# A change to a kernel

A Trainium2 kernel in raw Bass. Each change is traced through the code before it is run; then its result is given, and at the end why.

## The inputs

From the reference program:

~~~python
kernel_name = 'mk_sandwich_d1_jaxref_r8_f81cf0'
~~~

The reference program's inputs, by name, type and shape:

~~~text
L0_attn_u: float32 [16, 256, 256]
L0_attn_W_in: float32 [4640, 256]
L0_attn_z_bias: float32 [256]
L0_attn_conv_w: float32 [4352, 4]
L0_attn_conv_b: float32 [4352]
L0_attn_D: float32 [32]
L0_attn_rms_w: float32 [256]
L0_attn_W_out: float32 [256, 256]
L0_ffn_Wg: float32 [2, 256]
L0_ffn_W0a: float32 [512, 256]
L0_ffn_b0a: float32 [512]
L0_ffn_W0b: float32 [256, 512]
L0_ffn_b0b: float32 [256]
L0_ffn_W1a: float32 [512, 256]
L0_ffn_b1a: float32 [512]
L0_ffn_W1b: float32 [256, 512]
L0_ffn_b1b: float32 [256]
~~~

## The kernel

This version passes the check below. Parts that the changes do not touch are left out, as marked.

~~~python
from contextlib import ExitStack
import concourse.bass as bass
import numpy as np
from concourse import mybir
F32 = mybir.dt.float32
F32R = mybir.dt.float32r
BF16 = mybir.dt.bfloat16
ALU = mybir.AluOpType
ACT = mybir.ActivationFunctionType
P = 128
BATCH, SEQ, DM = 16, 256, 256
HEADS, NSTATE, HDIM, TAPS = 32, 64, 8, 4
PAIRS = BATCH // 2
TOK = 2 * SEQ
NBC = TOK // P
KT = DM // P
XT = HEADS * HDIM // P
NT = HEADS * NSTATE // P
TILES = XT + 2 * NT
QUADS, QH, QT = 4, 8, 8
SLOTS = 2 * NT
# ... lines 22 to 24 left out
EPS = 1e-5
LAG = 11
STEP = 4
# ... lines 28 to 51 stand in the diff
            jobs.append(f"ST{q}{tag}")
    if not first:
        if n == 15:
# ... lines 55 to 71 stand in the diff
    upto = -(s[:, None] <= s[None, :]).astype(np.float32)
    beyond = -(s[:, None] > s[None, :]).astype(np.float32)
    mats = np.stack([ident, upto, beyond], axis=1).reshape(P, 3 * P)
    pick = np.zeros((HPT, QH, NBC, P), np.float32)
    for part in range(3):
        for k in range(QH):
            pick[part * QH + k, k] = -1.0
# ... lines 79 to 85 left out
def mamba_block(nc, u, w_tiles, w_za, z_bias, conv_w, conv_b, d_skip, rms_w, w_out, mats, pick, marks, cs_dram, x1_dram):
    with ExitStack() as ctx:
# ... lines 88 to 96 left out
        bc = sb("bc", [P, 2 * QT, TOK])
        xT = sb("xT", [P, XT, TOK])
        u_in = sb("u_in", [P, NBC, DM])
        u_norm = sb("u_norm", [P, NBC, DM])
        xh_hi, xh_lo = sb("xh_hi", [P, KT, TOK], F32R), sb("xh_lo", [P, KT, TOK], F32R)
# ... lines 102 to 109 left out
        yT_hi, yT_lo = sb("yT_hi", [P, KT, TOK], F32R), sb("yT_lo", [P, KT, TOK], F32R)
# ... lines 111 to 117 left out
        cs_rest = sb("cs_rest", [HEADS, TOK])
        cs_parts = sb("cs_parts", [HEADS, 3, TOK], BF16)
# ... lines 120 to 128 left out
        ve, rstd = sb("ve", [P, NBC]), sb("rstd", [P, NBC])
# ... lines 130 to 136 left out
        p_t = [ps("p_t0"), ps("p_t1")]
        s_const, s_wld, s_wo = sem("s_const"), [sem("s_wld0"), sem("s_wld1")], sem("s_wo")
        s_wsplit, s_small = sem("s_wsplit"), sem("s_small")
        s_init, s_pick = sem("s_init"), sem("s_pick")
        s_u = sem("s_u")
        s_ln, s_lnpow = sem("s_ln"), sem("s_lnpow")
        s_tfull, s_tdone = sem("s_tfull"), sem("s_tdone")
        s_tc = sem("s_tc")
        s_proj = sem("s_proj")
        s_tap3 = sem("s_tap3")
        s_tap2, s_tap1, s_tap0 = sem("s_tap2"), sem("s_tap1"), sem("s_tap0")
        s_silu = sem("s_silu")
        s_xsilu, s_zsilu = sem("s_xsilu"), sem("s_zsilu")
        s_abs, s_sp1, s_sp2, s_sp = sem("s_abs"), sem("s_sp1"), sem("s_sp2"), sem("s_sp")
        s_parts = sem("s_parts")
# ... lines 152 to 154 left out
        s_g, s_m, s_y = sem("s_g"), sem("s_m"), sem("s_y")
        s_xdec, s_xskip = sem("s_xdec"), sem("s_xskip")
        s_yoff = sem("s_yoff")
        s_yev = sem("s_yev")
        s_yg, s_sq, s_ms, s_rms, s_yn = sem("s_yg"), sem("s_sq"), sem("s_ms"), sem("s_rms"), sem("s_yn")
        s_ln2, s_ln2pow, s_x1, s_x1out, s_ures = sem("s_ln2"), sem("s_ln2pow"), sem("s_x1"), sem("s_x1out"), sem("s_ures")
        s_xn2, s_held = sem("s_xn2"), sem("s_held")
        u_p = u.rearrange("(i b) (c p) d -> i p (b c) d", b=2, p=P)
        x1_p = x1_dram.rearrange("i (k p) d -> i p k d", p=P)
        def of_pass(t, i):
# ... lines 165 to 190 stand in the diff
        stage = bc[:, :, :].rearrange("p a b -> p (a b)")
        block = ctx.enter_context(nc.Block())
        @block.sync
        def _(sp_):
            w_src = w_tiles.rearrange("(k p) n -> p k n", p=P)
            sp_.dma_start(u_in[:], of_pass(u_p, 0)).then_inc(s_u, 16)
            sp_.dma_start(mats_sb[:], mats).then_inc(s_const, 16)
            sp_.dma_start(cw[:], conv_w).then_inc(s_const, 16)
            sp_.dma_start(cb[:], conv_b).then_inc(s_const, 16)
            sp_.dma_start(zb[:], z_bias.rearrange("(o n) -> o n", o=1).broadcast_to([P, DM])).then_inc(s_const, 16)
            sp_.dma_start(dsk[:], d_skip.rearrange("(o n) -> o n", o=1).broadcast_to([P, HEADS])).then_inc(s_const, 16)
            sp_.dma_start(rw[:], rms_w).then_inc(s_const, 16)
            sp_.dma_start(u_res[:, 0:2, :].rearrange("p a b -> p (a b)"),
                          w_out.rearrange("(k p) n -> p k n", p=P)).then_inc(s_wo, 16)
            sp_.dma_start(z_silu[:, 0:3, :].rearrange("p a b -> p (a b)")[:, 0:KT * ZA],
                          w_za.rearrange("(k p) n -> p k n", p=P)).then_inc(s_wo, 16)
            for c in range(4):
                if c >= 2:
                    sp_.wait_ge(s_wsplit, 2 * (c - 1))
                sp_.dma_start(stage[:, (c % 2) * WQ:(c % 2 + 1) * WQ],
# ... lines 211 to 219 stand in the diff
                    sp_.wait_ge(s_dmov[0], i * 32)
                    sp_.wait_ge(s_dmov[1], i * 32)
                sp_.dma_start(cs_dram.rearrange("a h n -> h a n"), cs_parts[:]).then_inc(s_csst, 16)
                sp_.wait_ge(s_csst, i * 16 + 16)
                sp_.sem_inc(s_held, 1)
                if not first:
                    sp_.wait_ge(s_d, i * SLOTS)
                else:
                    sp_.wait_ge(s_pick, 48)
                for part in range(3):
                    sp_.dma_start(d_stat[part * QH:(part + 1) * QH],
                                  cs_dram[part].rearrange("(q k) n -> k q n", k=QH)).then_inc(s_dstat, 16)
                for q in range(QUADS):
                    if q == 2 and not first:
                        residual(i - 1, i)
                    if q >= 2 or not first:
                        sp_.wait_ge(s_d, i * SLOTS + QH * (q - 1))
                    sp_.dma_start(d_mov[CSL:CSL + 3, q % 2],
                                  cs_dram[:, q * QH:(q + 1) * QH, :]).then_inc(s_dmov[q % 2], 16)
                    if q == 2 and not first:
                        store(i - 1)
            def residual(i, body):
                sp_.wait_ge(s_zsilu, body + 1)
                sp_.dma_start(u_res[:], of_pass(u_p, i)).then_inc(s_ures, 16)
            def store(i):
                sp_.wait_ge(s_x1, i + 1)
                sp_.dma_start(of_pass(x1_p, i), o_sb[:]).then_inc(s_x1out, 16)
            sp_.sem_inc(s_x1out, 16)
# ... lines 248 to 250 left out
            residual(PAIRS - 1, PAIRS - 1)
            store(PAIRS - 1)
            sp_.wait_ge(s_x1out, 16 * (PAIRS + 1))
        @block.tensor
        def _(pe):
            def split3(out, a, a2, b, b2, k, last, start=None):
                for m, (x, y) in enumerate(((a, b), (a, b2), (a2, b))):
# ... lines 258 to 271 stand in the diff
            def project(i, m):
# ... lines 273 to 279 stand in the diff
                r.then_inc(s_proj, 1)
            def project_za(i, c):
                t = open_job(f"ZA{c}", i)
                for k in range(KT):
                    cols = slice(c * P, (c + 1) * P)
                    r = split3(t[:, 0:ZA], xh_hi[:, k, cols], xh_lo[:, k, cols], za_hi[:, k], za_lo[:, k], k, k == KT - 1)
                r.then_inc(s_tfull, 1)
            def cumsums(i):
                t = open_job("CST", i)
                pe.wait_ge(s_sp, i + 1)
# ... lines 290 to 295 stand in the diff
                                         start=True, stop=True)
                r.then_inc(s_tfull, 1)
            def x_transposes(i):
                pe.wait_ge(s_xsilu, i + 1)
                for x in range(XT):
                    t = open_job(f"XT{x}", i)
                    for c in range(NBC):
                        r = nc.tensor.transpose(t[:, c * P:(c + 1) * P], xT[:, x, c * P:(c + 1) * P], ident)
                    r.then_inc(s_tfull, 1)
            def decay_exponents(i, g):
                q, k = g // QH, g % QH
                if not (isinstance(i, int) and i == 0 and g == 0):
                    pe.wait_ge(s_exp, i * SLOTS + g)
                if k == 0:
                    pe.wait_ge(s_dmov[q % 2], i * 32 + 16 * (q // 2 + 1))
                    if q == 0:
                        pe.wait_ge(s_dstat, i * 48 + 48)
                for c in range(NBC):
                    r = nc.tensor.matmul(p_d[:, c * P:(c + 1) * P], d_stat[:, q, c * P:(c + 1) * P],
                                         d_mov[:, q % 2, k, c * P:(c + 1) * P], start=True, stop=True)
# ... lines 316 to 323 stand in the diff
                tb = tile_of(q * QT + 2 * (k // 2))
                for c in range(NBC):
                    r = nc.tensor.matmul(p_g[g % 2][:, c * P:(c + 1) * P], bc[rows, tb, c * P:(c + 1) * P],
                                         bc[rows, tb + 1, c * P:(c + 1) * P], start=True, stop=True)
                r.then_inc(s_g, 1)
            def mix_x(i, g):
                q, k = g // QH, g % QH
                pe.wait_ge(s_m, i * SLOTS + g + 1)
                if k == 0 and not (isinstance(i, int) and i == 0 and q == 0):
                    pe.wait_ge(s_yev, i * 12 + 3 * q)
                if g == 0:
                    pe.wait_ge(s_tdone, job("XT1", i) + 1)
                for c in range(NBC):
                    r = nc.tensor.matmul(p_y[:, c * 64 + k * HDIM:c * 64 + (k + 1) * HDIM],
                                         mixed[:, g % NM, c * P:(c + 1) * P],
                                         x_tok[:, c, g * HDIM:(g + 1) * HDIM], start=True, stop=True)
# ... lines 340 to 345 stand in the diff
                        r = nc.tensor.transpose(t[:, (2 * j + b) * P:(2 * j + b + 1) * P],
                                                bc[:, tb, 2 * b * P:(2 * b + 1) * P], ident)
                r.then_inc(s_tfull, 1)
            def chunk_states(i, q, body, tag):
                t = open_job(f"ST{q}{tag}", body)
                pe.wait_ge(s_tdone, job(f"BT{q}1{tag}", body) + 1)
                pe.wait_ge(s_xdec, i + 1)
                for j in range(4):
                    for b in range(2):
                        a = (j % 2) * 2 + b
                        at = (2 * j + b) * 2 * HDIM
# ... lines 357 to 359 left out
                r.then_inc(s_tfull, 1)
            def y_from_state(i, q, body, tag):
                pe.wait_ge(s_tdone, job(f"ST{q}{tag}", body) + 1)
                for j in range(4):
                    for b in range(2):
                        tc_ = tile_of(q * QT + 2 * j + 1)
                        at = 256 + b * 64 + 2 * j * HDIM
                        r = nc.tensor.matmul(p_y[:, at:at + 2 * HDIM], bc[:, tc_, (2 * b + 1) * P:(2 * b + 2) * P],
                                             states[:, j, b, :], start=True, stop=True)
                r.then_inc(s_yoff, 1)
            def y_transposes(i, body):
                pe.wait_ge(s_yn, i * 4 + 4)
                for k in range(KT):
# ... lines 373 to 375 left out
                    r.then_inc(s_tfull, 1)
            def project_out(i, h, body):
                t = open_job(f"OP{h}-", body)
                pe.wait_ge(s_tdone, job("YT1-", body) + 1)
                for j in range(2):
                    for k in range(KT):
                        cols = slice((2 * h + j) * P, (2 * h + j + 1) * P)
                        r = split3(t[:, j * DM:(j + 1) * DM], yT_hi[:, k, cols], yT_lo[:, k, cols],
# ... lines 384 to 400 stand in the diff
                    x_transposes(i)
                if now:
                    if u in (0, 1):
                        b_transposes(ii, q, u, i, tag)
                    if u == 3:
                        chunk_states(ii, q, i, tag)
                    if u == 4:
# ... lines 408 to 429 stand in the diff
            with pe.Fori(1, PAIRS) as i:
                one_pass(i)
            for n in range(LAG + 1):
                attend(n, PAIRS, tail=True)
            y_transposes(PAIRS - 1, PAIRS)
            project_out(PAIRS - 1, 0, PAIRS)
# ... lines 436 to 472 stand in the diff
                if isinstance(i, int):
                    act.wait_ge(s_small, 2)
                else:
                    act.wait_ge(s_yg, i)
                nc.scalar.activation(z_silu[:].rearrange("p a b -> p (a b)"), z_raw[:].rearrange("p a b -> p (a b)"),
                                     ACT.Silu).then_inc(s_zsilu, 1)
# ... lines 479 to 485 left out
            def exp_cs(i):
                act.wait_ge(s_tdone, job("CSK", i) + 1)
# ... lines 488 to 492 left out
            def decays(i, g):
                act.wait_ge(s_d, i * SLOTS + g + 1)
                if not (isinstance(i, int) and i == 0 and g < NL):
                    act.wait_ge(s_m, i * SLOTS + g - NL + 1)
# ... lines 497 to 527 stand in the diff
                        squares(i - 1)
# ... lines 529 to 538 stand in the diff
            pool.memset(mhalf[:], -0.5).then_inc(s_init, 1)
            pool.memset(states[:].rearrange("p a b c -> p (a b c)"), 0.0).then_inc(s_init, 1)
# ... lines 541 to 544 left out
            def causal(i, g):
                pool.wait_ge(s_exp, i * SLOTS + g + 1)
                pool.sem_inc(s_held, 1)
                v = decay[:, g % NL].rearrange("p (c l) -> p c l", c=NBC)
                pool.affine_select(out=v, in_=v, compare_op=ALU.is_ge, fill=0.0, base=0,
                                   pattern=[[0, NBC], [1, P]], channel_multiplier=-1).then_inc(s_mask, 1)
            def pow_of(out, src, done, ready, value, i):
                pool.wait_ge(ready, value)
                pool.tensor_tensor(out, src, mhalf[:], ALU.pow).then_inc(done, 1)
            def x_scaled(i):
                pool.wait_ge(s_tdone, job("XT1", i) + 1)
# ... lines 556 to 564 left out
                for c in range(NBC):
                    pool.tensor_tensor(x_skip[:, c].rearrange("p (h d) -> p h d", d=HDIM),
                                       x_tok[:, c].rearrange("p (h d) -> p h d", d=HDIM),
                                       dsk[:].unsqueeze(2).broadcast_to([P, HEADS, HDIM]), ALU.mult)\
# ... lines 569 to 591 stand in the diff
        def _(dve):
            def split_weights(c):
# ... lines 594 to 598 left out
                nc.vector.tensor_tensor(w_lo[:, c // 2, cols], raw, w_hi[:, c // 2, cols].bitcast(F32),
                                        ALU.subtract).then_inc(s_wsplit, 1)
            def split_small():
                dve.wait_ge(s_const, 16 * 6)
# ... lines 603 to 608 left out
                za = z_silu[:, 0:3, :].rearrange("p a b -> p (a b)")[:, 0:KT * ZA]
                nc.vector.tensor_copy(za_hi[:].rearrange("p a b -> p (a b)"), za).then_inc(s_tc, 1)
                dve.wait_ge(s_tc, 4)
                nc.vector.tensor_tensor(wo_lo[:].rearrange("p a b -> p (a b)"), o_sb[:, 0:2].rearrange("p a b -> p (a b)"),
                                        wo_hi[:].rearrange("p a b -> p (a b)").bitcast(F32), ALU.subtract).then_inc(s_small, 1)
# ... lines 614 to 650 stand in the diff
                    dve.wait_ge(s_zsilu, i)
                nc.vector.tensor_tensor(z_raw[:, c], t[:, 0:DM], zb[:], ALU.add)
                nc.vector.tensor_copy(a_log[:, c], t[:, DM:ZA]).then_inc(s_tdone, 1)
            def flat(t):
                return t[:].rearrange("p a b -> p (a b)")
            def abs_a(i):
                dve.wait_ge(s_tdone, job("ZA3", i) + 1)
                nc.vector.scalar_tensor_tensor(out=flat(a_abs), in0=flat(a_log), scalar=-1.0, in1=flat(a_log),
                                               op0=ALU.mult, op1=ALU.max).then_inc(s_abs, 1)
            def softplus_sum(i):
                dve.wait_ge(s_sp2, i + 1)
                if not isinstance(i, int):
                    dve.wait_ge(s_tfull, jobs_before(i))
                nc.vector.scalar_tensor_tensor(out=flat(sp), in0=flat(a_log), scalar=0.0, in1=flat(a_abs),
                                               op0=ALU.max, op1=ALU.add).then_inc(s_sp, 1)
            def take_cs(i):
                t = take("CST", i)
                if not isinstance(i, int):
                    dve.wait_ge(s_csst, i * 16)
# ... lines 670 to 683 stand in the diff
                    t = take(f"XT{x}", i)
                    if not isinstance(i, int) and x == 0:
                        dve.wait_ge(s_y, i * SLOTS)
                        dve.wait_ge(s_xskip, i * 5)
                    nc.vector.tensor_copy(x_tok[:, :, x * P:(x + 1) * P],
                                          t[:].rearrange("p (c n) -> p c n", c=NBC)).then_inc(s_tdone, 1)
            def take_b(i, q, h, body, tag):
                t = take(f"BT{q}{h}{tag}", body)
                nc.vector.tensor_copy(b_tok[:, h], t[:]).then_inc(s_tdone, 1)
            def take_states(i, q, body, tag):
                t = take(f"ST{q}{tag}", body)
                if not (isinstance(i, int) and i == 0 and q == 0):
                    dve.wait_ge(s_yoff, i * QUADS + q)
                for e in range(2):
                    rows = slice(e * NSTATE, (e + 1) * NSTATE)
                    cols = slice(e * HDIM, (e + 1) * HDIM)
                    r = nc.vector.tensor_copy(states[rows, :, :, cols].rearrange("p a b c -> p (a b) c"),
                                              t[rows, 0:16 * HDIM].rearrange("p (a c) -> p a c", c=2 * HDIM)[:, :, cols])
# ... lines 702 to 708 stand in the diff
                dve.wait_ge(before, i * TILES + m + 1)
                nc.vector.scalar_tensor_tensor(out=d3[:, :, shift:], in0=src[:, :, :SEQ - shift], scalar=cw[:, m, w:w + 1],
                                               in1=d3[:, :, shift:], op0=ALU.mult, op1=ALU.add).then_inc(done, 1)
            def mix(i, g):
                dve.wait_ge(s_mask, i * SLOTS + g + 1)
                dve.wait_ge(s_g, i * SLOTS + g + 1)
                if not (isinstance(i, int) and i == 0 and g < NM):
                    dve.wait_ge(s_y, i * SLOTS + g - NM + 1)
                nc.vector.tensor_tensor(mixed[:, g % NM], p_g[g % 2][:], decay[:, g % NL], ALU.mult).then_inc(s_m, 1)
            def take_y(i, q):
                dve.wait_ge(s_y, i * SLOTS + (q + 1) * QH)
                dve.wait_ge(s_yoff, i * QUADS + q + 1)
# ... lines 721 to 730 left out
            def gate(i):
                dve.wait_ge(s_yev, i * 12 + 12)
                dve.wait_ge(s_zsilu, i + 1)
                dve.wait_ge(s_x1out, i * 16 + 16)
                nc.vector.tensor_tensor(flat(yg), flat(y_sum), flat(z_silu), ALU.mult).then_inc(s_yg, 1)
            def mean_squares(i):
                dve.wait_ge(s_sq, i * 4 + 4)
                nc.vector.tensor_scalar(ms[:], ss[:], 1.0 / DM, EPS, ALU.mult, ALU.add).then_inc(s_ms, 1)
            def rms_norm(i):
                dve.wait_ge(s_rms, i + 1)
                for c in range(NBC):
# ... lines 742 to 752 stand in the diff
            def layernorm_out(i, body):
                for c in range(NBC):
                    dve.wait_ge(s_tdone, job("OP1-", body) + 1)
                    nc.vector.bn_stats(stats2[:, c], o_sb[:, c]).then_inc(s_ln2, 1)
                for c in range(NBC):
                    dve.wait_ge(s_ln2, i * 9 + c + 1)
                    dve.sem_inc(s_held, 1)
# ... lines 760 to 762 left out
            def residual_sum(i):
                dve.wait_ge(s_ln2pow, i + 1)
                for c in range(NBC):
                    nc.vector.tensor_scalar(o_sb[:, c], o_sb[:, c], mv2[:, c, 0:1], rstd2[:, c:c + 1],
                                            ALU.subtract, ALU.mult).then_inc(s_xn2, 1)
# ... lines 768 to 799 stand in the diff
                        abs_a(i)
                    if n == 5:
# ... lines 802 to 810 stand in the diff
                        if n == 13:
                            mean_squares(i - 1)
                        if n == 14:
                            rms_norm(i - 1)
                        if n == 15:
# ... lines 816 to 834 stand in the diff
            take_yT(PAIRS - 1, PAIRS)
            take_out(PAIRS - 1, 0, PAIRS)
            take_out(PAIRS - 1, 1, PAIRS)
            layernorm_out(PAIRS - 1, PAIRS)
            residual_sum(PAIRS - 1)
def expert_block(nc, x1_dram, w_up, b_up, w_down, b_down, w_gate, mats, out):
    with ExitStack() as ctx:
# ... lines 842 to 856 left out
        xh_hi, xh_lo = sb("f_xh_hi", [P, KT, TOK], F32R), sb("f_xh_lo", [P, KT, TOK], F32R)
# ... lines 858 to 863 left out
        ve, rstd = sb("f_ve", [P, NBC]), sb("f_rstd", [P, NBC])
# ... lines 865 to 877 left out
        def of_pass(t, i):
            if isinstance(i, int):
                return t[i]
            return t[bass.ds(i, 1)].rearrange("o p k d -> (o p) k d")
# ... lines 882 to 894 left out
        def _(sp_):
            sp_.dma_start(x_in[:], of_pass(x1_p, 0)).then_inc(f_x, 16)
# ... lines 897 to 902 left out
            def one_pass(i):
                if not is_last(i):
                    sp_.wait_ge(f_ln, i * 13 + 13)
                    sp_.dma_start(x_in[:], of_pass(x1_p, i + 1)).then_inc(f_x, 16)
                if not start_only(i):
                    sp_.wait_ge(f_sum, i)
                sp_.dma_start(x_res[:], of_pass(x1_p, i)).then_inc(f_res, 16)
                sp_.wait_ge(f_sum, i + 1)
                sp_.dma_start(of_pass(out_p, i), y0[:]).then_inc(f_out, 16)
            run(sp_, one_pass)
            sp_.wait_ge(f_out, 16 * PAIRS)
# ... lines 914 to 982 left out
        def _(pool):
            def norm_pow(i):
                pool.wait_ge(f_ln, i * 13 + 9)
                pool.tensor_tensor(rstd[:], ve[:], mhalf[:], ALU.pow).then_inc(f_pow, 1)
# ... lines 987 to 996 left out
        def _(dve):
# ... lines 998 to 1003 left out
            def norm_stats(i):
                dve.wait_ge(f_x, i * 16 + 16)
                for c in range(NBC):
                    nc.vector.bn_stats(stats[:, c], x_in[:, c]).then_inc(f_ln, 1)
                for c in range(NBC):
                    dve.wait_ge(f_ln, i * 13 + c + 1)
                    dve.sem_inc(f_held, 1)
                    nc.vector.bn_aggr(mv[:, c], stats[:, c]).then_inc(f_ln, 1)
                dve.wait_ge(f_ln, i * 13 + 8)
                nc.vector.tensor_scalar(ve[:], mv[:, :, 1], EPS, None, ALU.add).then_inc(f_ln, 1)
            def norm_apply(i):
                dve.wait_ge(f_pow, i + 1)
                if not start_only(i):
                    dve.wait_ge(f_tr, i * KT)
                for c in range(NBC):
                    nc.vector.tensor_scalar(x_norm[:, c], x_in[:, c], mv[:, c, 0:1], rstd[:, c:c + 1],
                                            ALU.subtract, ALU.mult).then_inc(f_ln, 1)
# ... lines 1021 to 1095 left out
def kernel(L0_attn_u, L0_attn_W_in, L0_attn_z_bias, L0_attn_conv_w, L0_attn_conv_b, L0_attn_D, L0_attn_rms_w,
# ... lines 1097 to 1101 left out
    rows = lay_out()
# ... lines 1103 to 1136 left out
~~~

## The check

Each version is built for the chip and then run in the instruction-level simulator with its race detector on. The run must end, and the outputs must be finite and agree with the reference within bounds. A version can fail by a data race, a semaphore race, a deadlock, NaN or inf, wrong values, a read of memory that it has not written, or a refusal by the build. The simulator fills memory that was never written with NaN and refuses most reads of bytes that still belong to an earlier tile.

## Change 1, to the kernel above

~~~diff
--- before.py
+++ after.py
@@ -28,24 +28,18 @@
 GUARDS = P // STEP - 1
 CSL = 3 * QH
 HPT = CSL + 3 + GUARDS
-def shared_jobs(first):
-    jobs = ["XH0", "XH1"]
-    for n in range(SLOTS):
-        jobs += slot_jobs(n, first)
-    return jobs
 def slot_jobs(n, first):
     jobs = []
     if n < NBC:
         jobs.append(f"ZA{n}")
-    if n == 6:
-        jobs += ["CST", "CSK"]
+    if n in (6, 7):
+        jobs.append("CST" if n == 6 else "CSK")
     if n == LAG:
         jobs += ["XT0", "XT1"]
     g = n - LAG
-    prev = g < 0
     q, u = (g % SLOTS) // QH, g % QH
-    tag = "-" if prev else ""
-    if not (prev and first):
+    tag = "-" if g < 0 else ""
+    if g >= 0 or not first:
         if u in (0, 1):
             jobs.append(f"BT{q}{u}{tag}")
         if u == 3:
@@ -55,17 +49,26 @@
             jobs += ["YT0-", "YT1-"]
         if n in (16, 17):
             jobs.append(f"OP{n - 16}-")
+    if n == SLOTS - 1:
+        jobs += ["XH0+", "XH1+"]
     return jobs
-JOBS = {True: shared_jobs(True), False: shared_jobs(False)}
+JOBS = {first: sum((slot_jobs(n, first) for n in range(SLOTS)), []) for first in (True, False)}
 TAIL_JOBS = ["BT30-", "BT31-", "ST3-", "YT0-", "YT1-", "OP0-", "OP1-"]
+JOBS_AHEAD = KT
 JOBS_FIRST, JOBS_EACH = len(JOBS[True]), len(JOBS[False])
+assert JOBS_EACH % 2 == 0
+LEAD = [3, 2, 1, 1, 1, 1, 1, 2]
+def decays_of(n):
+    return range(LEAD[(n - 1) % QH], LEAD[n % QH] + 1)
+def seq(n):
+    return (1, 3)[n] if n < 2 else n + XT
 def lay_out():
     nx, ns = HEADS * HDIM, HEADS * NSTATE
-    rows = list(range(nx))
+    first = {0: 0, 2: P}
     for t in range(NT):
-        rows += range(nx + t * P, nx + (t + 1) * P)
-        rows += range(nx + ns + t * P, nx + ns + (t + 1) * P)
-    return np.array(rows)
+        first[seq(2 * t)] = nx + t * P
+        first[seq(2 * t + 1)] = nx + ns + t * P
+    return np.concatenate([np.arange(P) + first[m] for m in range(TILES)])
 def constants():
     s = np.arange(P)
     ident = np.eye(P, dtype=np.float32)
@@ -165,26 +168,33 @@
             if isinstance(i, int):
                 return t[i]
             return t[bass.ds(i, 1)].rearrange("o p k d -> (o p) k d")
+        def jobs_before(i):
+            if isinstance(i, int) and i == 0:
+                return JOBS_AHEAD
+            return i * JOBS_EACH + (JOBS_AHEAD + JOBS_FIRST - JOBS_EACH)
+        def place(name, i):
+            if isinstance(i, int) and i == PAIRS:
+                return TAIL_JOBS.index(name)
+            return JOBS[isinstance(i, int) and i == 0].index(name)
         def job(name, i):
-            if isinstance(i, int) and i == 0:
-                return JOBS[True].index(name)
-            if isinstance(i, int) and i == PAIRS:
-                return JOBS_FIRST + JOBS_EACH * (PAIRS - 1) + TAIL_JOBS.index(name)
-            return i * JOBS_EACH + (JOBS_FIRST - JOBS_EACH + JOBS[False].index(name))
-        def jobs_before(i):
-            return i * JOBS_EACH + (JOBS_FIRST - JOBS_EACH)
+            return jobs_before(i) + place(name, i)
         def bank(name, i):
-            if isinstance(i, int) and i == 0:
-                return JOBS[True].index(name) % 2
-            if isinstance(i, int) and i == PAIRS:
-                return (JOBS_FIRST + JOBS_EACH * (PAIRS - 1) + TAIL_JOBS.index(name)) % 2
-            return (JOBS_FIRST + JOBS[False].index(name)) % 2
-        assert JOBS_EACH % 2 == 0
+            ahead = jobs_before(i) if isinstance(i, int) else JOBS_AHEAD + JOBS_FIRST
+            return (ahead + place(name, i)) % 2
         def heads_at(n, i):
             g = n - LAG
             if g >= 0:
                 return (i, g)
             return None if isinstance(i, int) and i == 0 else (i - 1, g + SLOTS)
+        def decay_heads(n, i):
+            found = []
+            for d in decays_of(n):
+                g = n - LAG + d
+                if g >= 0:
+                    found.append((i, g))
+                elif not (isinstance(i, int) and i == 0):
+                    found.append((i - 1, g + SLOTS))
+            return found
         def tile_of(n):
             return n % (2 * QT)
         WQ = TILES * P // 2
@@ -211,9 +221,8 @@
                               w_src[:, c // 2, (c % 2) * WQ:(c % 2 + 1) * WQ]).then_inc(s_wld[c % 2], 16)
             def one_pass(i):
                 first = isinstance(i, int)
-                if not first:
-                    sp_.wait_ge(s_ln, i * 13)
-                    sp_.dma_start(u_in[:], of_pass(u_p, i)).then_inc(s_u, 16)
+                sp_.wait_ge(s_ln, i * 13 + 13)
+                sp_.dma_start(u_in[:], of_pass(u_p, (i + 1) % PAIRS)).then_inc(s_u, 16)
                 sp_.wait_ge(s_parts, i * 3 + 3)
                 sp_.sem_inc(s_held, 1)
                 if not first:
@@ -258,14 +267,12 @@
                     r = nc.tensor.matmul(out, x, y, start=(k == 0 and m == 0), stop=(last and m == 2))
                 return r
             def open_job(name, i):
-                j = job(name, i)
-                if not (isinstance(j, int) and j < 2):
-                    pe.wait_ge(s_tdone, j - 1)
+                pe.wait_ge(s_tdone, job(name, i) - 1)
                 return p_t[bank(name, i)]
-            def norm_transposes(i):
+            def norm_transposes(i, body):
                 pe.wait_ge(s_ln, i * 13 + 13)
                 for k in range(KT):
-                    t = open_job(f"XH{k}", i)
+                    t = p_t[k] if body is None else open_job(f"XH{k}+", body)
                     for c in range(NBC):
                         r = nc.tensor.transpose(t[:, c * P:(c + 1) * P], u_norm[:, c, k * P:(k + 1) * P], ident)
                     r.then_inc(s_tfull, 1)
@@ -273,7 +280,7 @@
                 if not (isinstance(i, int) and i == 0 and m < 2):
                     pe.wait_ge(s_tap0, i * TILES + m - 1)
                 if m == 0:
-                    pe.wait_ge(s_tdone, job("XH1", i) + 1)
+                    pe.wait_ge(s_tdone, jobs_before(i))
                 for k in range(KT):
                     cols = slice(m * P, (m + 1) * P)
                     r = split3(p_proj[m % 2][:], w_hi[:, k, cols], w_lo[:, k, cols], xh_hi[:, k], xh_lo[:, k], k, k == KT - 1)
@@ -290,6 +297,7 @@
                 for c in range(NBC):
                     r = nc.tensor.matmul(t[0:HEADS, c * P:(c + 1) * P], sp[:, c], upto, start=True, stop=True)
                 r.then_inc(s_tfull, 1)
+            def token_cumsums(i):
                 t = open_job("CSK", i)
                 for c in range(NBC):
                     r = nc.tensor.matmul(t[:, c * HEADS:(c + 1) * HEADS], upto if c % 2 else beyond, sp[:, c],
@@ -316,8 +324,8 @@
                 r.then_inc(s_d, 1)
             def scores(i, g):
                 q, k = g // QH, g % QH
-                if k == 0:
-                    pe.wait_ge(s_silu, i * QUADS + q + 1)
+                if k % 2 == 0:
+                    pe.wait_ge(s_silu, i * NT + 4 * q + k // 2 + 1)
                 if not (isinstance(i, int) and i == 0 and g < 2):
                     pe.wait_ge(s_m, i * SLOTS + g - 1)
                 rows = slice((g % 2) * NSTATE, (g % 2 + 1) * NSTATE)
@@ -340,6 +348,7 @@
                 r.then_inc(s_y, 1)
             def b_transposes(i, q, h, body, tag):
                 t = open_job(f"BT{q}{h}{tag}", body)
+                pe.wait_ge(s_silu, i * NT + 4 * q + 2 * h + 2)
                 for j in range(2):
                     for b in range(2):
                         tb = tile_of(q * QT + 2 * (2 * h + j))
@@ -384,17 +393,16 @@
                                    wo_hi[:, k], wo_lo[:, k], k, k == KT - 1)
                 r.then_inc(s_tfull, 1)
             def attend(n, i, tail=False):
-                at = (lambda m: (i - 1, m - LAG + SLOTS) if m - LAG < 0 else None) if tail else (lambda m: heads_at(m, i))
-                ahead = at(n + 1) if n + 1 < SLOTS else (i, n + 1 - LAG)
-                if ahead:
-                    decay_exponents(*ahead)
-                now = at(n)
+                for ii, g in decay_heads(n, i):
+                    if not tail or ii is not i:
+                        decay_exponents(ii, g)
+                now = None if tail and n >= LAG else heads_at(n, i)
                 if now:
                     ii, g = now
                     q, u = g // QH, g % QH
                     tag = "-" if n - LAG < 0 else ""
                     scores(ii, g)
-                behind = heads_at(n - 1, i) if n >= 1 else (None if isinstance(i, int) and i == 0 else (i - 1, SLOTS - 1 - LAG))
+                behind = heads_at(n - 1, i)
                 if behind:
                     mix_x(*behind)
                 if n == LAG and not tail:
@@ -408,22 +416,28 @@
                         y_from_state(ii, q, i, tag)
             def one_pass(i):
                 first = isinstance(i, int)
-                norm_transposes(i)
-                project(i, 0)
-                project(i, 1)
                 for n in range(SLOTS):
-                    project(i, XT + n)
+                    if n == 0:
+                        attend(n, i)
+                    if n < XT:
+                        project(i, 2 * n)
+                    project(i, seq(n))
                     if n < NBC:
                         project_za(i, n)
                     if n == 6:
                         cumsums(i)
-                    attend(n, i)
+                    if n == 7:
+                        token_cumsums(i)
+                    if n:
+                        attend(n, i)
                     if not first:
                         if n == 15:
                             y_transposes(i - 1, i)
                         if n in (16, 17):
                             project_out(i - 1, n - 16, i)
+                norm_transposes(i + 1, i)
             pe.wait_ge(s_const, 16 * 6)
+            norm_transposes(0, None)
             pe.wait_ge(s_wsplit, 8)
             pe.wait_ge(s_small, 2)
             one_pass(0)
@@ -436,37 +450,33 @@
             project_out(PAIRS - 1, 1, PAIRS)
         @block.scalar
         def _(act):
-            def newest_tap(i, m):
-                if m >= XT:
-                    n = m - XT
+            def newest_tap(i, m, n=None):
+                if n is not None:
                     q, j = n // QT, (n % QT) // 2
-                    if q >= 2:
+                    if q >= 2 or not isinstance(i, int):
                         act.wait_ge(s_g, i * SLOTS + (q - 2) * QH + 2 * j + 2)
                         act.wait_ge(s_yoff, i * QUADS + q - 1)
-                    elif not isinstance(i, int):
-                        act.wait_ge(s_g, i * SLOTS + (q - 2) * QH + 2 * j + 2)
-                        act.wait_ge(s_yoff, i * QUADS + q - 1)
-                    elif m == XT:
+                    elif n == 0:
                         act.wait_ge(s_wsplit, 8)
                     dst = bc[:, tile_of(n)]
                 else:
-                    if m == 0:
-                        if isinstance(i, int):
-                            act.wait_ge(s_const, 16 * 6)
-                        else:
-                            act.wait_ge(s_tfull, jobs_before(i))
-                    dst = xT[:, m]
+                    if m == 0 and isinstance(i, int):
+                        act.wait_ge(s_const, 16 * 6)
+                    elif m == 0:
+                        act.wait_ge(s_tfull, jobs_before(i))
+                    dst = xT[:, m // 2]
                 act.wait_ge(s_proj, i * TILES + m + 1)
                 nc.scalar.activation(dst, p_proj[m % 2][:], ACT.Identity, bias=cb[:, m:m + 1],
                                      scale=cw[:, m, TAPS - 1:TAPS]).then_inc(s_tap3, 1)
-            def silu_group(i, q):
+            def silu_pairs(i, q, h):
                 act.wait_ge(s_tap0, i * TILES + XT + (q + 1) * QT)
-                t0 = tile_of(q * QT)
-                v = bc[:, t0:t0 + QT].rearrange("p a b -> p (a b)")
-                nc.scalar.activation(v, v, ACT.Silu).then_inc(s_silu, 1)
+                for j in (2 * h, 2 * h + 1):
+                    t0 = tile_of(q * QT + 2 * j)
+                    v = bc[:, t0:t0 + 2].rearrange("p a b -> p (a b)")
+                    nc.scalar.activation(v, v, ACT.Silu).then_inc(s_silu, 1)
             def silu_x(i):
                 v = xT[:].rearrange("p a b -> p (a b)")
-                act.wait_ge(s_tap0, i * TILES + XT)
+                act.wait_ge(s_tap0, i * TILES + 3)
                 nc.scalar.activation(v, v, ACT.Silu).then_inc(s_xsilu, 1)
             def silu_z(i):
                 act.wait_ge(s_tdone, job("ZA3", i) + 1)
@@ -497,31 +507,26 @@
                 nc.scalar.activation(decay[:, g % NL], p_d[:], ACT.Exp).then_inc(s_exp, 1)
             def squares(i):
                 act.wait_ge(s_yg, i + 1)
-                if not (isinstance(i, int) and i == 0):
-                    act.wait_ge(s_ms, i)
-                for c in range(NBC):
-                    if not (isinstance(i, int) and i == 0 and c == 0):
-                        act.wait_ge(s_sq, i * NBC + c)
+                for c in range(NBC):
                     nc.scalar.activation(y_sum[:, c], yg[:, c], ACT.Square, accum_out=ss[:, c:c + 1]).then_inc(s_sq, 1)
             def one_pass(i):
                 first = isinstance(i, int)
-                newest_tap(i, 0)
-                newest_tap(i, 1)
                 for n in range(SLOTS):
-                    ahead = heads_at(n + 1, i) if n + 1 < SLOTS else (i, n + 1 - LAG)
-                    if ahead:
-                        decays(*ahead)
-                    newest_tap(i, XT + n)
+                    if n < XT:
+                        newest_tap(i, 2 * n)
+                    newest_tap(i, seq(n), n)
+                    if n % QT in (1, 2):
+                        q, h = (n // QT - 1) % QUADS, n % QT - 1
+                        if n > QT or not first:
+                            silu_pairs(i if n > QT else i - 1, q, h)
+                        if n == QT + 1:
+                            silu_x(i)
+                        if n == 2 * QT + 2:
+                            silu_z(i)
+                    for head in decay_heads(n, i):
+                        decays(*head)
                     if n == 5:
                         softplus(i)
-                    if n % QT == 1:
-                        q = (n // QT - 1) % QUADS
-                        if n > QT or not first:
-                            silu_group(i if n > QT else i - 1, q)
-                        if n == QT + 1:
-                            silu_x(i)
-                        if n == 2 * QT + 1:
-                            silu_z(i)
                     if n == 12:
                         exp_cs(i)
                     if n == 13 and not first:
@@ -529,10 +534,12 @@
             one_pass(0)
             with act.Fori(1, PAIRS) as i:
                 one_pass(i)
-            for n in range(LAG - 1):
-                decays(PAIRS - 1, n + 1 - LAG + SLOTS)
-                if n == 1:
-                    silu_group(PAIRS - 1, QUADS - 1)
+            for n in range(LAG):
+                if n in (1, 2):
+                    silu_pairs(PAIRS - 1, QUADS - 1, n - 1)
+                for ii, g in decay_heads(n, PAIRS):
+                    if ii < PAIRS:
+                        decays(ii, g)
             squares(PAIRS - 1)
         @block.gpsimd
         def _(pool):
@@ -569,23 +576,26 @@
                         .then_inc(s_xskip, 1)
             def one_pass(i):
                 first = isinstance(i, int)
-                pow_of(rstd[:], ve[:], s_lnpow, s_ln, i * 13 + 9, i)
                 for n in range(SLOTS):
-                    ahead = heads_at(n + 1, i) if n + 1 < SLOTS else (i, n + 1 - LAG)
-                    if ahead:
-                        causal(*ahead)
+                    for head in decay_heads(n, i):
+                        causal(*head)
                     if n == 12:
                         x_scaled(i)
                     if not first:
                         if n == 14:
                             pow_of(rms[:], ms[:], s_rms, s_ms, i, i)
-                        if n == 18:
+                        if n == 19:
                             pow_of(rstd2[:], ve2[:], s_ln2pow, s_ln2, i * 9, i)
+                    if n == 24:
+                        pow_of(rstd[:], ve[:], s_lnpow, s_ln, i * 13 + 22, i)
+            pow_of(rstd[:], ve[:], s_lnpow, s_ln, 9, 0)
             one_pass(0)
             with pool.Fori(1, PAIRS) as i:
                 one_pass(i)
-            for n in range(LAG - 1):
-                causal(PAIRS - 1, n + 1 - LAG + SLOTS)
+            for n in range(LAG):
+                for ii, g in decay_heads(n, PAIRS):
+                    if ii < PAIRS:
+                        causal(ii, g)
             pow_of(rms[:], ms[:], s_rms, s_ms, PAIRS, PAIRS)
             pow_of(rstd2[:], ve2[:], s_ln2pow, s_ln2, PAIRS * 9, PAIRS)
         @block.vector
@@ -614,37 +624,42 @@
                 nc.vector.tensor_tensor(za_lo[:].rearrange("p a b -> p (a b)"), za,
                                         za_hi[:].rearrange("p a b -> p (a b)").bitcast(F32), ALU.subtract).then_inc(s_small, 1)
             TC0 = 4
-            def layernorm_in(i):
-                dve.wait_ge(s_u, i * 16 + 16)
-                if not isinstance(i, int):
-                    dve.wait_ge(s_x1out, i * 16)
-                    dve.wait_ge(s_tfull, jobs_before(i))
-                for c in range(NBC):
+            def norm_stats(i, blocks):
+                if 0 in blocks:
+                    dve.wait_ge(s_u, i * 16 + 16)
+                for c in blocks:
                     nc.vector.bn_stats(stats[:, c], u_in[:, c]).then_inc(s_ln, 1)
-                for c in range(NBC):
-                    dve.wait_ge(s_ln, i * 13 + c + 1)
-                    dve.sem_inc(s_held, 1)
+            def norm_variance(i):
+                dve.wait_ge(s_ln, i * 13 + 4)
+                dve.sem_inc(s_held, 1)
+                for c in range(NBC):
                     nc.vector.bn_aggr(mv[:, c], stats[:, c]).then_inc(s_ln, 1)
                 dve.wait_ge(s_ln, i * 13 + 8)
                 nc.vector.tensor_scalar(ve[:], mv[:, :, 1], EPS, None, ALU.add).then_inc(s_ln, 1)
+            def norm_apply(i, body):
                 dve.wait_ge(s_lnpow, i + 1)
+                if body is not None:
+                    dve.wait_ge(s_x1out, body * 16 + 16)
                 for c in range(NBC):
                     nc.vector.tensor_scalar(u_norm[:, c], u_in[:, c], mv[:, c, 0:1], rstd[:, c:c + 1],
                                             ALU.subtract, ALU.mult).then_inc(s_ln, 1)
             def take(name, i):
                 dve.wait_ge(s_tfull, job(name, i) + 1)
                 return p_t[bank(name, i)]
-            def split_job(name, i, hi, lo, count):
-                t = take(name, i)
+            def split_job(t, hi, lo, count):
                 nc.vector.tensor_copy(hi, t[:]).then_inc(s_tc, 1)
                 dve.wait_ge(s_tc, count)
                 nc.vector.tensor_tensor(lo, t[:], hi.bitcast(F32), ALU.subtract).then_inc(s_tdone, 1)
-            def take_norm(i):
-                if not isinstance(i, int):
-                    dve.wait_ge(s_proj, i * TILES)
+            def take_norm(body):
+                if body is not None:
+                    dve.wait_ge(s_proj, body * TILES + TILES)
                 for k in range(KT):
-                    base = i * 4 + (TC0 + k + 1 - 2) if not isinstance(i, int) else TC0 + k + 1
-                    split_job(f"XH{k}", i, xh_hi[:, k], xh_lo[:, k], base)
+                    if body is None:
+                        dve.wait_ge(s_tfull, k + 1)
+                        split_job(p_t[k], xh_hi[:, k], xh_lo[:, k], TC0 + k + 1)
+                    else:
+                        done = TC0 + 2 if isinstance(body, int) else body * 4 + (TC0 + 2)
+                        split_job(take(f"XH{k}+", body), xh_hi[:, k], xh_lo[:, k], done + k + 1)
             def take_za(i, c):
                 t = take(f"ZA{c}", i)
                 if not isinstance(i, int) and c == 0:
@@ -670,14 +685,15 @@
                 cs = t[0:HEADS, :]
                 nc.vector.tensor_copy(cs_parts[:, 0], cs).then_inc(s_parts, 1)
                 dve.wait_ge(s_parts, i * 3 + 1)
-                nc.vector.tensor_tensor(cs_rest[:], cs, cs_parts[:, 0], ALU.subtract).then_inc(s_parts, 1)
-                dve.wait_ge(s_parts, i * 3 + 2)
-                nc.vector.tensor_copy(cs_parts[:, 1], cs_rest[:]).then_inc(s_tdone, 1)
+                nc.vector.tensor_tensor(cs_rest[:], cs, cs_parts[:, 0], ALU.subtract).then_inc(s_tdone, 1)
+            def take_token_cs(i):
+                dve.wait_ge(s_tdone, job("CST", i) + 1)
+                nc.vector.tensor_copy(cs_parts[:, 1], cs_rest[:]).then_inc(s_parts, 1)
                 t = take("CSK", i)
                 if not isinstance(i, int):
                     dve.wait_ge(s_ecs, i)
                 nc.vector.tensor_copy(flat(cs_k), t[:, 0:NBC * HEADS]).then_inc(s_tdone, 1)
-                dve.wait_ge(s_tdone, job("CST", i) + 1)
+                dve.wait_ge(s_parts, i * 3 + 2)
                 nc.vector.tensor_tensor(cs_parts[:, 2], cs_rest[:], cs_parts[:, 1], ALU.subtract).then_inc(s_parts, 1)
             def take_x(i):
                 for x in range(XT):
@@ -702,7 +718,8 @@
                 r.then_inc(s_tdone, 1)
             def taps(i, m, w):
                 shift = TAPS - 1 - w
-                dst = xT[:, m] if m < XT else bc[:, tile_of(m - XT)]
+                n = {1: 0, 3: 1}.get(m, m - XT)
+                dst = xT[:, m // 2] if m in (0, 2) else bc[:, tile_of(n)]
                 d3 = dst.rearrange("p (b t) -> p b t", b=2)
                 src = p_proj[m % 2][:].rearrange("p (b t) -> p b t", b=2)
                 before, done = {2: (s_tap3, s_tap2), 1: (s_tap2, s_tap1), 0: (s_tap1, s_tap0)}[w]
@@ -742,11 +759,7 @@
                     nc.vector.tensor_scalar(yg[:, c], yg[:, c], rms[:, c:c + 1], None, ALU.mult).then_inc(s_yn, 1)
             def take_yT(i, body):
                 for k in range(KT):
-                    if isinstance(i, int):
-                        count = TC0 + 4 * (PAIRS - 1) + 2 + k + 1
-                    else:
-                        count = body * 4 + (TC0 + k + 1)
-                    split_job(f"YT{k}-", body, yT_hi[:, k], yT_lo[:, k], count)
+                    split_job(take(f"YT{k}-", body), yT_hi[:, k], yT_lo[:, k], body * 4 + (TC0 + k + 1))
             def take_out(i, h, body):
                 t = take(f"OP{h}-", body)
                 nc.vector.tensor_copy(o_sb[:, 2 * h:2 * h + 2].rearrange("p a b -> p (a b)"), t[:]).then_inc(s_tdone, 1)
@@ -768,32 +781,38 @@
                 dve.wait_ge(s_xn2, i * 4 + 4)
                 dve.wait_ge(s_ures, i * 16 + 16)
                 nc.vector.tensor_tensor(flat(o_sb), flat(o_sb), flat(u_res), ALU.add).then_inc(s_x1, 1)
-            def slot_attention(n, i, tail=False):
-                now = ((i - 1, n - LAG + SLOTS) if n < LAG else None) if tail else heads_at(n, i)
+            def slot_jobs_done(n, i, tail=False):
+                now = None if tail and n >= LAG else heads_at(n, i)
                 if now:
                     ii, g = now
                     q, h = g // QH, g % QH
                     tag = "-" if n < LAG else ""
-                    mix(ii, g)
                     if h in (0, 1):
                         take_b(ii, q, h, i, tag)
                     if h == 3:
                         take_states(ii, q, i, tag)
-                behind = heads_at(n - 1, i) if n >= 1 else (None if isinstance(i, int) and i == 0 else (i - 1, SLOTS - 1 - LAG))
+                behind = heads_at(n - 1, i)
                 if behind and behind[1] % QH == QH - 1:
                     take_y(behind[0], behind[1] // QH)
             def one_pass(i):
                 first = isinstance(i, int)
-                layernorm_in(i)
-                take_norm(i)
-                for w in (2, 1, 0):
-                    taps(i, 0, w)
-                    taps(i, 1, w)
                 for n in range(SLOTS):
-                    taps(i, XT + n, 2)
-                    if n:
-                        taps(i, XT + n - 1, 0)
-                    taps(i, XT + n, 1)
+                    now = heads_at(n, i)
+                    if n == 0 and now:
+                        mix(*now)
+                    if n < XT:
+                        if n:
+                            taps(i, 2 * n - 1, 0)
+                        taps(i, 2 * n, 2)
+                        taps(i, 2 * n, 1)
+                    m = seq(n)
+                    taps(i, m - 1, 0)
+                    taps(i, m, 2)
+                    if n == LAG:
+                        take_x(i)
+                    if n and now:
+                        mix(*now)
+                    taps(i, m, 1)
                     if n < NBC:
                         take_za(i, n)
                     if n == NBC:
@@ -802,9 +821,9 @@
                         softplus_sum(i)
                     if n == 6:
                         take_cs(i)
-                    if n == LAG:
-                        take_x(i)
-                    slot_attention(n, i)
+                    if n == 7:
+                        take_token_cs(i)
+                    slot_jobs_done(n, i)
                     if not first:
                         if n == 12:
                             gate(i - 1)
@@ -816,19 +835,32 @@
                             take_yT(i - 1, i)
                         if n in (16, 17):
                             take_out(i - 1, n - 16, i)
-                        if n == 17:
+                        if n == 18:
                             layernorm_out(i - 1, i)
-                        if n == 19:
+                        if n == 20:
                             residual_sum(i - 1)
+                    if n in (22, 23):
+                        norm_stats(i + 1, (0, 1) if n == 22 else (2, 3))
+                    if n == 24:
+                        norm_variance(i + 1)
+                    if n == 26:
+                        norm_apply(i + 1, i)
                 taps(i, TILES - 1, 0)
+                take_norm(i)
             split_small()
+            norm_stats(0, range(NBC))
+            norm_variance(0)
+            norm_apply(0, None)
+            take_norm(None)
             for c in range(4):
                 split_weights(c)
             one_pass(0)
             with dve.Fori(1, PAIRS) as i:
                 one_pass(i)
             for n in range(LAG + 1):
-                slot_attention(n, PAIRS, tail=True)
+                if n < LAG:
+                    mix(*heads_at(n, PAIRS))
+                slot_jobs_done(n, PAIRS, tail=True)
             gate(PAIRS - 1)
             mean_squares(PAIRS - 1)
             rms_norm(PAIRS - 1)
~~~

### Trace

1. Hunks in diff order.
 - Job table: CST and CSK go to slots 6 and 7, and XH0+/XH1+ end slot 31. JOBS_AHEAD, LEAD, decays_of, seq and a new row order are added.
 - Job numbers, `bank`, `decay_heads`: the values of `s_tdone`/`s_tfull` and the parity of `p_t`.
 - SP: `u_in` for pass i+1 is loaded once `s_ln` reaches i*13+13.
 - PE: norm transposes at the end of a body, `s_silu` counted per pair, decay exponents by `decay_heads`, and `attend(0)` placed before the projections of slot 0.
 - ACT: `newest_tap` renumbered, `silu_pairs`, `squares` without its inner waits, decays after the taps of a slot.
 - Pool: causal by `decay_heads`, pow moved to slot 24.
 - DVE: norm split into stats, variance and apply in slots 22 to 26; `take_norm` at body end; `mix` moved; `take_token_cs` split off.

2. Job count. JOBS_AHEAD = 2 covers the two early XH jobs, so the first ZA0 is job 2 and `open_job` waits `s_tdone` >= 1. For body 1, `jobs_before(1)` is 2 + JOBS_FIRST, and that includes XH0+/XH1+ of body 0. `project` at m == 0 waits `s_tdone` at that count, so xh is complete. The assert keeps the parity constant over bodies. This count agrees with itself.

3. Tile order. `seq` gives 1, 3, 4, ..., 33, while slots 0 and 1 also run m = 0 and 2. Slot 0 projects 0, 1; slot 1 projects 2, 3; slot n >= 2 projects n+2, up to 33. That is 34 = TILES, in ascending m, matching `act.wait_ge(s_proj, i * TILES + m + 1)`. `lay_out` puts x at 0 and 2 and B/C pairs at the rest. `silu_x` wants `s_tap0` >= i*34 + 3, which is m = 0, 1, 2. Consistent.

4. Input norm early. Each pass adds 4 + 4 + 1 + 4 = 13 to `s_ln`; pool's i*13 + 22 is the ve count of pass i+1. Could bn_stats of pass i+1 read the old u_in? SP loads only after the four applies of pass i, and `norm_stats` waits `s_u` >= (i+1)*16 + 16, so it reads the new bytes. At body 7 the index wraps to 0 and a ninth, unused norm is made from loaded data. The four bn_aggr follow `dve.wait_ge(s_ln, i * 13 + 4)`, the count of all four bn_stats. u_norm is rewritten after `take_norm` has waited for the earlier transposes.

5. `squares` loses its waits on `s_ms` and `s_sq`. The four activations touch different c slices of yg, y_sum and ss. Could ss still be in use by the previous mean? `mean_squares` increments s_ms, pool's pow waits for it, `rms_norm` waits s_rms, and the next `gate`, behind that on DVE, supplies the s_yg that `squares` awaits. Ordered through semaphores.

6. cs parts. Cumulative `s_parts`: part 0 gives 1, part 1 gives 2, part 2 gives 3 per pass. cs_rest is published by the CST increment of `s_tdone`, and `take_token_cs` waits for that before reading. The last subtraction waits i*3 + 2. Covered.

7. The decay schedule. LEAD = [3, 2, 1, 1, 1, 1, 1, 2]. decays_of(0) = range(2, 4) = 2, 3; slots 1 and 2 are empty; 3 to 6 give 1; slot 7 gives range(1, 3) = 1, 2. Eight heads per eight slots, without gaps. In pass 0, head 0 has n + d = 11, in slot 8. In slot 31 (31 % 8 = 7) the heads are 21 and 22. In slot 0 of the next body they are g = -11+2+32 = 23 and g = 24 of pass i-1.

8. Two heads in one slot with the one bank p_d: does the second proceed? `pe.wait_ge(s_exp, i * SLOTS + g)` for head g needs head g-1 exponentiated by ACT. In slot 16 of pass 0, heads 7 and 8: PE first issues `project(i, seq(16))`, then attends. ACT slot 16 runs `newest_tap`, whose s_proj is satisfied, then `decays` of head 7, which frees head 8. No cycle through this wait there. How far `decays` may run ahead of `mix` depends on NL, whose line is left out.

9. Slot 0 of body 1 has another order. PE: `if n == 0: attend(n, i)` comes first, and `project(i, 0)` only after it. Inside `attend(0, 1)`, `decay_exponents(0, 23)` waits s_exp >= 23, which slot 31 of body 0 supplies (heads 0 to 22). Then `decay_exponents(0, 24)` waits s_exp >= 24, so head 23 must have been exponentiated.

10. Who does head 23? ACT in slot 0 of body 1: `newest_tap(i, 2 * n)` and `newest_tap(i, seq(n), n)` stand before `for head in decay_heads(n, i): decays(*head)`. `newest_tap(1, 0)` waits s_proj >= 34 + 0 + 1 = 35. Body 0 gave exactly 34 (step 3). The 35th is `project(1, 0)`, behind PE's stalled `attend(0)`.

11. Could another place break the circle? s_proj is incremented in `project` alone among the printed lines, and s_exp by `decays` alone; ACT and PE each take their own stream in order at a wait. The norm transposes at the end of body 0 add to s_tfull, not s_proj. DVE's early `mix` in slot 0 needs scores of head 21, which PE issues after the decay exponents, so DVE stalls as well. So PE waits for s_exp 24, ACT for s_proj 35, and each is behind the other.

12. Is body 0 exempt? At i = 0, `decay_heads(0, 0)` is empty, so nothing waits there. The tail has no `newest_tap` in front of `decays`, so it would be clear too. Only the bodies 1 to 7 have this order, and body 1 meets it first whatever the timing.

13. Weighing: the norm, cs, squares and tile numbering changes close on printed waits. The circle between `decay_exponents(0, 24)` on PE and `newest_tap(1, 0)` on ACT is certain on every schedule, and no data fault was found before it. The forecast is a deadlock at the start of the second pass.

Verdict before the run: it deadlocks (chance of passing: 5 in 100).

### Result

The version deadlocked.

~~~text
DeadlockException: Deadlock detected!
simulate(): machine quiescent with 6 timeline(s) still parked — deadlock:
  Core 0: PE waits for ACT, ACT waits for PE.
  The program has branches, so an instruction said to be still to come may never run.
  Core 0: PE is stuck at I-919 (RegisterAlu, just before kernel.py:322): s_exp (Sem133) is 23 and must be >= 24. ACT I-2617 (Activation, kernel.py:507) would add 1, but comes 7 instructions after I-2592, where ACT is stuck; 40 more instructions would add to it.
  Core 0: ACT is stuck at I-2592 (Activation, kernel.py:469): s_proj (Sem114) is 34 and must be >= 35. PE I-954 (Matmult, kernel.py:267) would add 1, but comes 22 instructions after I-919, where PE is stuck; 33 more instructions would add to it.
  Core 0: SP is stuck at I-109 (EventSemaphore, just before kernel.py:231): s_parts (Sem126) is 3 and must be >= 6. DVE I-4030 (TensorCopy, kernel.py:686) would add 1, but comes 84 instructions after I-3854, where DVE is stuck; 2 more instructions would add to it.
  Core 0: PL is stuck at I-3184 (EventSemaphore, just before kernel.py:556): s_exp (Sem133) is 23 and must be >= 24. ACT I-2617 (Activation, kernel.py:507) would add 1, but comes 7 instructions after I-2592, where ACT is stuck; 40 more instructions would add to it.
  Core 0: DVE is stuck at I-3854 (RegisterAlu, just before kernel.py:734): s_g (Sem135) is 21 and must be >= 22. PE I-931 (Matmult, kernel.py:334) would add 1, but comes 9 instructions after I-919, where PE is stuck; 42 more instructions would add to it.
~~~

## Trying a fix

Steps 9 to 11 found this circle: PE's s_exp 23 of 24 is head 24's wait in `attend(0)`, and ACT's s_proj 34 of 35 is `newest_tap(1, 0)`. Slot 0 on ACT must serve `decays` before the taps; PE's and DVE's early order can stay.

~~~diff
--- before.py
+++ after.py
@@ -513,4 +513,7 @@
                 first = isinstance(i, int)
                 for n in range(SLOTS):
+                    if n == 0:
+                        for head in decay_heads(n, i):
+                            decays(*head)
                     if n < XT:
                         newest_tap(i, 2 * n)
@@ -524,6 +527,7 @@
                         if n == 2 * QT + 2:
                             silu_z(i)
-                    for head in decay_heads(n, i):
-                        decays(*head)
+                    if n:
+                        for head in decay_heads(n, i):
+                            decays(*head)
                     if n == 5:
                         softplus(i)
~~~

ACT now exponentiates head 23 from s_d 24, which frees PE for head 24, the scores and then `project(1, 0)`. Every count stays, since only the order within slot 0 changes. `decays` of head 24 needs s_m 25 - NL: body 0 gives 21 and the early `mix` gives 22, so NL of 3 or more suffices, which is likely. The remaining risk is a race or a wrong value in later bodies that the deadlock hid. Chance of passing: 87 in 100.

The patched version passed the check.

The pass confirms that with `decays` first in slot 0 of ACT the circle is gone and nothing it hid fails the check; the patched version was not run on a chip. The patch cures the fault and keeps the early `attend(0)` and `mix`. It gives up ACT's taps running ahead of the two decay heads in slot 0. Moving PE's `attend(0)` behind both projections of slot 0, `project(i, 0)` and `project(i, 1)`, is another place to mend. Behind the first alone it would not do: ACT's second tap of slot 0 also stands before `decays` and would wait for the second projection. The bound on NL follows from the printed waits, but the value of NL stands on a left-out line.

## Why change 1 failed

Rule, from the code: a wait is unsatisfiable when its only next increment stands behind an instruction that waits on what the waiter issues only later, after that wait.

Before the change, PE projected m = 0 and 1 before its first `attend`, in the order of ACT's taps, and issued one decay head per slot.

The waits are real semaphores, so a chip would hang too: the Trainium skill's page on debugging hangs lists unsatisfiable semaphore waits as a cause.

The trace in hindsight. The forecast of a deadlock at the start of the second pass was right, and steps 9 to 11 decided it. Step 11's stall of DVE at the scores of head 21 is also confirmed.

Step 8 left the run-ahead of `decays` open because the line of NL is left out. The patched version passes with the same schedule except for ACT's order in slot 0, so in the simulator that doubt is settled, and the check found no fault in what steps 2 to 6 closed.

To carry over. When one engine's work in a loop slot is moved ahead of its other work, check for each wait in the moved work that the engine which is to satisfy it does so before it waits on what the first engine issues later. Two items in a slot that write the same part of one buffer, which another engine must read in between, bring such a wait between them.
